# A change to a kernel

A Trainium2 kernel in raw Bass. Each change is traced through the code before it is run; then its result is given, and at the end why.

## The inputs

The reference program's inputs, by name, type and shape:

~~~text
L0_attn_x: float32 [2, 1024, 128]
L0_attn_time_maa_x: float32 [128]
L0_attn_time_maa: float32 [4, 1, 1, 128]
L0_attn_maa_w1: float32 [128, 128]
L0_attn_maa_w2: float32 [4, 32, 128]
L0_attn_decay_w1: float32 [64, 128]
L0_attn_decay_w2: float32 [64, 128]
L0_attn_aaa_w1: float32 [16, 128]
L0_attn_aaa_w2: float32 [16, 128]
L0_attn_kkk_w1: float32 [16, 128]
L0_attn_kkk_w2: float32 [16, 128]
L0_attn_gate_w1: float32 [128, 128]
L0_attn_gate_w2: float32 [128, 128]
L0_attn_ma_w1: float32 [16, 128]
L0_attn_ma_w2: float32 [16, 128]
L0_attn_mk_w1: float32 [16, 128]
L0_attn_mk_w2: float32 [16, 128]
L0_attn_time_decay: float32 [128]
L0_attn_time_faaaa: float32 [128]
L0_attn_time_aaaaa: float32 [128]
L0_attn_time_misc_a: float32 [128]
L0_attn_time_misc_k: float32 [128]
L0_attn_Wr: float32 [128, 128]
L0_attn_Wk: float32 [128, 128]
L0_attn_Wv: float32 [128, 128]
L0_attn_Wo: float32 [128, 128]
L0_attn_ln_w: float32 [128]
L0_attn_ln_b: float32 [128]
L0_ffn_Wqkv: float32 [6, 128, 3072]
L0_ffn_q_scale: float32 [6, 64]
L0_ffn_k_scale: float32 [6, 64]
L0_ffn_Wo: float32 [6, 1024, 128]
L0_ffn_ln_g: float32 [6, 128]
L0_ffn_ln_b: float32 [6, 128]
L0_ffn_W1: float32 [6, 128, 682]
L0_ffn_b1: float32 [6, 682]
L0_ffn_W2: float32 [6, 341, 128]
L0_ffn_b2: float32 [6, 128]
~~~

## The kernel

This version passes the check below. Parts that the changes do not touch are left out, as marked.

~~~python
from collections import namedtuple
from contextlib import ExitStack
import numpy as np
import concourse.bass as bass
from concourse import mybir
from concourse.bass import ds
F32 = mybir.dt.float32
BF16 = mybir.dt.bfloat16
ALU = mybir.AluOpType
ACT = mybir.ActivationFunctionType
AX = mybir.AxisListType.X
P = 128
B, T, C = 2, 1024, 128
N = B * T
HEADS, HS = 16, 8
# ... lines 16 to 21 left out
DEPTH, DH, WINDOW = 6, 64, 32
AH = 16
INNER = AH * DH
PAIRS = AH // 2
# ... lines 26 to 29 left out
WINDOWS = P // WINDOW
QK_SCALE = 8.0
MASKED = -1e30
STREAM = DEPTH * BLOCKS
class Signal:
    def __init__(self, signals, name, per=1, credit=0):
        self.sem, self.per, self.credit = signals.semaphore(name), per, credit
    def after(self, turn, part=None):
        return (turn + self.credit) * self.per + (self.per if part is None else part)
class PhaseSignals(ExitStack):
# ... lines 40 to 42 left out
    def semaphore(self, name):
# ... lines 44 to 46 left out
        sem = self.semaphore(name)
# ... lines 48 to 65 left out
V_MAAX, V_MAA, V_DECAY, V_AAAAA, V_MISCA, V_MISCK, V_FAAAA, V_LNW, V_LNB, V_ONE, V_YEPS, V_LNEPS, V_FLOOR, V_NFLOOR, V_NAAAAA = \
# ... lines 67 to 70 left out
def build_projections(nc, a, t, loads, banks, v_dram, v_rep, xx, mix):
    with PhaseSignals(nc) as sems, ExitStack() as ctx:
        def sig(name, **kw):
            return Signal(sems, name, **kw)
# ... lines 75 to 84 left out
        xx_made, mix_made, lo_made, gt_made = sig("xx_made", per=1), sig("mix_made"), sig("lo_made"), sig("gt_made")
        h1_made, h2_made, k_made = sig("h1_made", per=2), sig("h2_made", per=2), sig("k_made")
        xm_scaled = [sig(f"xm_scaled{g}") for g in range(4)]
        xm_made = [sig(f"xm_made{g}") for g in range(4)]
        r_made, v_made, g_made, z_made = sig("r_made"), sig("v_made"), sig("g_made"), sig("z_made", per=2)
        a_made, ma_made, mk_made, kk_made = sig("a_made", per=2), sig("ma_made"), sig("mk_made"), sig("kk_made")
        gain_step, k_gained, summed = sig("gain_step", per=2), sig("k_gained"), sig("w_summed")
# ... lines 92 to 126 left out
        def _(sp):
# ... lines 128 to 131 left out
            for j in range(GROUPS):
                sp.wait_ge(v_made.sem, j + 1)
                sp.dma_start(v_dram[:, g_of[j]], t["v"][:, g_of[j]]).then_inc(v_stored.sem, 16)
                if j == 0:
                    sp.wait_ge(v_stored.sem, 16)
                    for h in range(HEADS):
                        rows = slice(HS * h, HS * (h + 1))
                        sp.dma_start(v_rep[rows, :, :, :].rearrange("p i l c -> p i (l c)"),
                                     v_dram[rows, g_of[0]].unsqueeze(0).to_broadcast([HS, HS, GROUP])).then_inc(v_copied.sem, 16)
# ... lines 141 to 157 left out
        def _(dve):
            dve.wait_ge(loaded_first.sem, 16 * len(FIRST_LOADS))
            nc.vector.tensor_scalar(vecs[:, V_NAAAAA:V_NAAAAA + 1], vecs[:, V_AAAAA:V_AAAAA + 1], -1.0, None, ALU.mult).then_inc(negated.sem, 1)
            for s in range(B):
                at, n = SEQ_CHUNKS * s, (CHUNK - 1) * CHUNKS + SEQ_CHUNKS * s
                nc.vector.tensor_scalar(xx[:, at:at + 1], xT[:, at:at + 1], -1.0, None, ALU.mult).then_inc(xx_made.sem, 1)
                nc.vector.tensor_tensor(xx[:, at + 1:at + SEQ_CHUNKS], xT[:, n:n + SEQ_CHUNKS - 1], xT[:, at + 1:at + SEQ_CHUNKS],
                                        ALU.subtract).then_inc(xx_made.sem, 1)
            for j in range(GROUPS):
                at, end = max(GROUP * j, CHUNKS), GROUP * (j + 1)
                nc.vector.tensor_tensor(xx[:, at:end], xT[:, at - CHUNKS:end - CHUNKS], xT[:, at:end], ALU.subtract).then_inc(xx_made.sem, 1)
# ... lines 169 to 226 left out
        def _(act):
# ... lines 228 to 239 left out
            for name, j in order:
                if name in ("a", "g2"):
                    act.wait_ge(done[name].sem, j + 1)
                if name == "a":
                    act.wait_ge(done["lo"].sem, GROUPS)
                    act.wait_ge(negated.sem, 1)
                    nc.scalar.activation(t["a"][:, g_of[j]], bank("a", j)[:, :], ACT.Sigmoid, bias=vecs[:, V_AAAAA:V_AAAAA + 1]).then_inc(a_made.sem, 1)
                    nc.scalar.activation(unheld[:, g_of[j]], bank("a", j)[:, :], ACT.Sigmoid, scale=-1.0,
                                         bias=vecs[:, V_NAAAAA:V_NAAAAA + 1]).then_inc(a_made.sem, 1)
# ... lines 249 to 260 left out
                for out, (r0, r1), func, column in outs:
                    bias = 0.0 if column is None else vecs[r0:r1, column:column + 1]
                    nc.scalar.activation(out[r0:r1, cols(out, j)], bank(name, j)[r0:r1, :], func, bias=bias).then_inc(made.sem, 1)
def build_steps(nc, a, sems, ctx, t, banks, v_dram, v_rep, state, y, zy, x_mid, x):
    def sig(name, **kw):
        return Signal(sems, name, **kw)
# ... lines 267 to 269 left out
    RATE = float(np.exp(-0.5))
# ... lines 271 to 283 left out
    soft, gain_made, growth_made, decay_made, decay_again = sig("soft", per=3), sig("gain_made"), sig("growth_made"), sig("decay_made"), sig("decay_again")
    kk_unit, kk_gated = sig("kk_unit"), sig("kk_gated")
    a_made, b_made, r_made, k_made = sig("a_step_made"), sig("b_step_made"), sig("r_step_made"), sig("k_step_made")
    v_copied = sig("v_copied", per=16 * HEADS)
# ... lines 288 to 293 left out
    s_copied, y_product, y_read, ended = sig("s_copied"), sig("y_product"), sig("y_read", per=2), sig("scan_ended")
# ... lines 295 to 316 left out
        sig(n) for n in ("stat_made", "mv_made", "ln_log", "ln_made", "normed", "mid_turned", "x_copied"))
# ... lines 318 to 324 left out
    def step(tile, l):
        return tile[:, CHUNKS * l:CHUNKS * (l + 1)].unsqueeze(1).to_broadcast([P, HS, CHUNKS])
# ... lines 327 to 332 left out
    def in_heads(ap, n):
        return ap.unsqueeze(2).to_broadcast([P, n, HEADS_IN, HS])
    def head_mask(n):
        return t["quadmask"][:, :].unsqueeze(1).unsqueeze(3).to_broadcast([P, n, HEADS_IN, HS])
# ... lines 337 to 349 left out
    def sync(sp):
        for j in range(1, GROUPS):
            if j >= 2:
                sp.wait_ge(vk_added.sem, STEPS * (j - 1))
            for h in range(HEADS):
                part = slice(HS * h, HS * (h + 1))
                sp.dma_start(vk[j % 2][part, :, :, :].rearrange("p i l c -> p i (l c)"),
                             v_dram[part, g_of[j]].unsqueeze(0).to_broadcast([HS, HS, GROUP])).then_inc(v_copied.sem, 16)
# ... lines 358 to 361 left out
    def scalar(act):
# ... lines 363 to 367 left out
        def absolutes(j):
# ... lines 369 to 371 left out
            nc.scalar.activation(relu_z[:, :], z, ACT.Relu, scale=-1.0).then_inc(z_relu.sem, 1)
            nc.scalar.activation(z, z, ACT.Abs).then_inc(z_abs.sem, 1)
            act.wait_ge(z_abs.sem, j + 1)
            nc.scalar.activation(z, z, ACT.Exp, scale=-1.0).then_inc(z_exp.sem, 1)
        def log_z(j):
# ... lines 377 to 379 left out
            nc.scalar.activation(Z_BANK[:, :], t["z"][:, g_of[j]], ACT.Ln, bias=vecs[:, V_ONE:V_ONE + 1]).then_inc(z_log.sem, 1)
        def inverse_norm(j):
            act.wait_ge(ss_product.sem, j + 1)
            nc.scalar.activation(KK_BANK[:, :], KK_BANK[:, :], ACT.Relu, bias=vecs[:, V_NFLOOR:V_NFLOOR + 1]).then_inc(kk_floor.sem, 1)
            act.wait_ge(kk_floor.sem, j + 1)
            nc.scalar.activation(KK_BANK[:, :], KK_BANK[:, :], ACT.Ln, bias=vecs[:, V_FLOOR:V_FLOOR + 1]).then_inc(kk_log.sem, 1)
            act.wait_ge(kk_log.sem, j + 1)
            nc.scalar.activation(KK_BANK[:, :], KK_BANK[:, :], ACT.Exp, scale=-0.5).then_inc(kk_norm.sem, 1)
        def decays(j):
            nc.scalar.activation(decay[:, CHUNKS + GROUP * j:CHUNKS + GROUP * (j + 1)], t["w"][:, g_of[j]], ACT.Exp,
                                 scale=-RATE).then_inc(decay_made.sem, 1)
        def key_gain(j):
            act.wait_ge(soft.sem, soft.after(j))
            nc.scalar.activation(Z_BANK[:, :], Z_BANK[:, :], ACT.Exp).then_inc(gain_made.sem, 1)
        def growths(j):
            act.wait_ge(k_made.sem, j + 1)
            nc.scalar.activation(Z_BANK[:, :], t["w"][:, g_of[j]], ACT.Exp, scale=RATE).then_inc(growth_made.sem, 1)
        def decays_again(j):
            act.wait_ge(b_made.sem, j + 1)
            nc.scalar.activation(Z_BANK[:, :], t["w"][:, g_of[j]], ACT.Exp, scale=-RATE).then_inc(decay_again.sem, 1)
# ... lines 400 to 407 left out
        def read_y(l):
            act.wait_ge(y_product.sem, y_product.after(l))
            out = y[:, :].rearrange("p (c l) -> p l c", l=CHUNK)[:, l:l + 1, :]
            nc.scalar.activation(out, Y_BANKS[l % 2][:, 0:CHUNKS].unsqueeze(1), ACT.Copy).then_inc(y_read.sem, 1)
            out = zy.rearrange("p s (c l) -> p l s c", l=CHUNK)[:, l:l + 1, :, :]
            nc.scalar.activation(out, Y_BANKS[l % 2][:, CHUNKS:2 * CHUNKS].rearrange("p (s c) -> p s c", s=B).unsqueeze(1),
# ... lines 414 to 420 left out
        def shift_bonus(j):
            act.wait_ge(bonus_made.sem, GROUPS)
            out = bonus[:, g_of[j]]
            nc.scalar.activation(out, out, ACT.Identity, bias=vecs[:, V_LNB:V_LNB + 1]).then_inc(bonus_shifted.sem, 1)
# ... lines 425 to 427 left out
        def inverse_y(j):
            act.wait_ge(var_product.sem, place(j) + 1)
            nc.scalar.activation(ysq[:, g_of[j]], VAR_BANKS[place(j) % 2][:, :], ACT.Ln, scale=1.0 / HS,
                                 bias=vecs[:, V_YEPS:V_YEPS + 1]).then_inc(y_log.sem, 1)
            act.wait_ge(y_log.sem, place(j) + 1)
            nc.scalar.activation(ysq[:, g_of[j]], ysq[:, g_of[j]], ACT.Exp, scale=-0.5).then_inc(y_recip.sem, 1)
        def inverse_ln(j):
            var = ln_mv[:, PER * j:PER * (j + 1), 1]
            act.wait_ge(mv_made.sem, PER * (place(j) + 1))
            nc.scalar.activation(var, var, ACT.Ln, bias=vecs[:, V_LNEPS:V_LNEPS + 1]).then_inc(ln_log.sem, 1)
            act.wait_ge(ln_log.sem, place(j) + 1)
            nc.scalar.activation(var, var, ACT.Exp, scale=-0.5).then_inc(ln_made.sem, 1)
# ... lines 440 to 485 left out
    def vector(dve):
# ... lines 487 to 490 left out
        nc.vector.tensor_copy(rows(S_BANKS[1][:, :]), t["rowmask"][:, :].unsqueeze(2).to_broadcast([P, HS, CHUNKS])).then_inc(s_set.sem, 1)
# ... lines 492 to 499 left out
        def soft_growth(j):
            dve.wait_ge(soft.sem, soft.after(j, 2))
            nc.vector.scalar_tensor_tensor(out=Z_BANK[:, :], in0=t["w"][:, g_of[j]], scalar=RATE, in1=Z_BANK[:, :],
                                           op0=ALU.mult, op1=ALU.subtract).then_inc(soft.sem, 1)
# ... lines 504 to 569 left out
        last = decay[:, N:N + CHUNKS].unsqueeze(1).to_broadcast([P, HS, CHUNKS])
# ... lines 571 to 647 left out
        def norm_x(j):
            dve.wait_ge(ln_made.sem, place(j) + 1)
            for n in range(PER * j, PER * (j + 1)):
                nc.vector.tensor_scalar(x_mid[:, n, :], x_tok[:, n, :], ln_mv[:, n, 0:1], ln_mv[:, n, 1:2],
                                        ALU.subtract, ALU.mult).then_inc(normed.sem, 1)
# ... lines 653 to 897 left out
PT = PAIR * P
RING = WINDOW + PAIR * P
V_SLOTS = 4
QUARTERS = PAIRS // 2
LAYER_WIDTHS = (("wqkv", 3 * INNER), ("wo", INNER), ("w1", 2 * FF), ("w2", len(FF_PARTS) * C), ("qk_gain", 4 * DH))
def build_stream(nc, a, sems, ctx, banks, x, x_mid, early, mixed, out):
    def sb(name, shape, dt=F32):
        return ctx.enter_context(nc.sbuf_tensor(name, list(shape), dt))
    def sig(name, per=1, credit=2):
        return Signal(sems, name, per, credit)
    def two(name, shape):
        return [sb(f"{name}{u}", shape) for u in range(2)]
    ident, masks_f, spread_f, norm_gb, eps, b1, b2, tables, spread16, mask16, centring, mean_ones, floor, minus_floor = (
        early[n] for n in ("ident", "mask_f", "spread_f", "norm_gb", "eps", "b1", "b2", "tables", "spread16", "mask16", "centring", "mean_ones",
                           "floor", "minus_floor"))
    xf = sb("xf", (P, N))
    wqkv, wo, w1, w2, qk_gain = ((early[name], sb(f"{name}_1", (P, width))) for name, width in LAYER_WIDTHS)
    gains, v_tok = two("gains", (P, 4, DH)), [sb(f"v_tok{u}", (P, INNER)) for u in range(V_SLOTS)]
    squares = sb("squares", (P, 2 * INNER))
    rot = sb("rot", (P, 3, 2 * INNER))
    turned, qk, rnorm = rot[:, 1, :], (rot[:, 0, :], rot[:, 2, :]), two("rnorm", (P, 2 * AH))
    q_T, k_T = sb("q_T", (P, PAIRS, P)), sb("k_T", (P, PAIRS, RING))
    v_shift = two("v_shift", (P, INNER))
    probs, p_T = two("probs", (P, PAIRS, 2, DH)), two("p_T", (P, 2, AH, WINDOW))
    p_blocks = sb("p_blocks", (P, 2, AH, WINDOW))
    o_T = sb("o_T", (P, PAIRS, PT))
    peak, total = two("peak", (P, 2, PAIRS)), two("total", (P, AH))
    xm = sb("xm", (P, B, T + 1))
    cent_sq, rstd, xn, xn_T = (sb(n, (P, PT)) for n in ("cent_sq", "rstd", "xn", "xn_T"))
    gate_T, ff_T = sb("gate_T", (P, len(FF_PARTS), PT)), sb("ff_T", (P, len(FF_PARTS), PT))
    CONSTS = 9
    const_loaded, masks_made = sig("const_loaded", credit=0), sig("masks_made", credit=0)
    LAYER_LOADS = 5
    w_loaded = sig("w_loaded", per=16 * LAYER_LOADS, credit=0)
    cleared = sig("cleared", credit=0)
    CLEARED = 2
    cleared_early = sig("cleared_early", credit=0)
    CLEARED_EARLY = 3
    x_ready = sig("x_ready", per=2, credit=BLOCK_PAIRS)
    gains_made = sig("gains_made")
    qk_product, v_product, squared = sig("qk_product", per=4), sig("st_v_product", per=2), sig("squared", per=4)
    rotated, rot_added, ss_made, above_floor = sig("rotated", per=4), sig("rot_added", per=4), sig("ss_made", per=2), sig("above_floor")
# ... lines 940 to 946 stand in the diff
    cent_squared, var_product, var_log, rstd_made = sig("cent_squared"), sig("st_var_product"), sig("var_log"), sig("rstd_made")
    x_normed, xnT_made = sig("x_normed"), sig("xnT_made")
    gate_product, gate_made, a_product = sig("up_gate_product", per=2), sig("gate_made", per=3), sig("up_a_product", per=2)
    ff_made, y2_product = sig("ff_made", per=3), sig("y2_product")
    Q_BANKS, K_BANKS, V_BANKS, FF_BANK = (banks[1], banks[2]), (banks[0], banks[1]), (banks[2], banks[0]), banks[3]
    QK_BANKS = Q_BANKS + K_BANKS
    S_BANKS, T_BANKS = (banks[4], banks[5]), (banks[6], banks[7])
    LAST = STREAM - 1
    LAST_PAIR = LAST // PAIR
    LAST_S_BANKS, BESIDE_FF_BANK, FINAL_BANKS = (banks[0], banks[1]), banks[2], S_BANKS
    FINAL_PARTS = ((0, 4), (4, 8), (8, 12), (12, 14), (14, 16))
    final_stats, final_mv = sb("fi_stats", (P, BLOCKS, 6)), sb("fi_mv", (P, BLOCKS, 2))
    f_turned, f_added, f_counted, f_gathered, f_log, f_inverted, f_normed, f_stored = (
        sig(n, credit=0) for n in ("fi_turned", "fi_added", "fi_counted", "fi_gathered", "fi_log", "fi_inverted", "fi_normed", "fi_stored"))
    def s_banks(n):
        return LAST_S_BANKS if n == LAST else S_BANKS
    def o_banks(n):
        return T_BANKS if n == LAST - 1 else s_banks(n)
    def ff_bank(m):
        return BESIDE_FF_BANK if m == LAST_PAIR - 1 else FF_BANK
    def layer_cols(tile, n, width, at=0, size=None):
        return tile[(n // BLOCKS) % 2][:, at:at + (width if size is None else size)]
    def by_head(ap):
        return ap.rearrange("p (h d) -> p h d", d=DH)
    def shifted_tokens(buf, n, count):
        s, t0 = (n % BLOCKS) // SEQ_BLOCKS, P * (n % SEQ_BLOCKS)
        return buf[:, s, t0:t0 + count]
    def halves(buf, m):
        s, t0 = (PAIR * m % BLOCKS) // SEQ_BLOCKS, P * (PAIR * m % SEQ_BLOCKS)
        return [(slice(0, 64), buf[0:64, s, t0:t0 + PT]), (slice(64, P), buf[64:P, s, t0 + 1:t0 + 1 + PT])]
    def ring_at(n):
        return WINDOW + P * (n % 2)
    def stream(turn):
        for n in range(STREAM):
            def at(lag, stage, *which):
                if 0 <= n - lag < STREAM:
                    stage(n - lag, *which)
            def pair(lag, stage, *which):
                if 0 <= n - lag < STREAM and (n - lag) % PAIR == PAIR - 1:
                    stage((n - lag) // PAIR, *which)
            turn(at, pair)
    def load_layer(sp, layer, slot):
        for tile, name, width in ((wqkv, "wqkv", 3 * INNER), (wo, "wo", INNER), (w1, "w1", 2 * FF), (w2, "w2", len(FF_PARTS) * C)):
            sp.dma_start(tile[slot][:, :], a[name][ds(layer, 1), :, :].rearrange("l p n -> p (l n)")).then_inc(w_loaded.sem, 16)
        sp.dma_start(qk_gain[slot][:, :], a["qk_gain"][ds(layer, 1), :].to_broadcast([P, 4 * DH])).then_inc(w_loaded.sem, 16)
# ... lines 992 to 998 left out
    def sync(sp):
        def place_v(n):
# ... lines 1001 to 1004 left out
            sp.dma_start(v_shift[u][WINDOW:P, :], tok[0:P - WINDOW, :]).then_inc(v_placed.sem, 16)
            sp.dma_start(v_shift[u][0:WINDOW, :], last[P - WINDOW:P, :]).then_inc(v_placed.sem, 16)
        def place_p(n):
            sp.wait_ge(p_turned.sem, p_turned.after(n))
            sp.wait_ge(o_product.sem, o_product.after(n - 2))
            sp.wait_ge(p_placed.sem, p_placed.after(n - 1))
            for w in range(WINDOWS):
                for half in range(2):
                    row = DH * (w // 2) + WINDOW * half
                    sp.dma_start(p_T[n % 2][row:row + WINDOW, w % 2, :, :], p_blocks[WINDOW * w:WINDOW * (w + 1), half, :, :]).then_inc(p_placed.sem, 16)
# ... lines 1015 to 1019 left out
        for s in (v_placed, p_placed):
            sp.sem_inc(s.sem, s.credit * s.per)
# ... lines 1022 to 1047 left out
    def gpsimd(pool):
        for s in (gains_made, rot_added, qk_made, halo_made, p_normed):
            pool.sem_inc(s.sem, s.credit * s.per)
# ... lines 1051 to 1054 left out
        nc.gpsimd.tensor_tensor(out=centring[:, :], in0=ident[:, :], in1=mean_ones[:, :], op=ALU.subtract).then_inc(masks_made.sem, 1)
        pool.wait_ge(*mixed)
        def table_gains(n):
            pool.wait_ge(w_loaded.sem, w_loaded.after(n // BLOCKS))
            pool.wait_ge(rotated.sem, rotated.after(n - 2))
            nc.gpsimd.tensor_tensor(out=gains[n % 2][:, :, :].rearrange("p f d -> p (f d)"),
                                    in0=tables[:, ds(n % SEQ_BLOCKS, 1), :].rearrange("p n c -> p (n c)"),
                                    in1=layer_cols(qk_gain, n, 4 * DH), op=ALU.mult).then_inc(gains_made.sem, 1)
        def add_turned(n, i):
            part = slice(INNER * i, INNER * (i + 1))
            pool.wait_ge(rotated.sem, rotated.after(n, 2 * (i + 1)))
            half = DH // 2
# ... lines 1067 to 1070 left out
        def unit(n, i):
# ... lines 1072 to 1074 left out
            nc.gpsimd.tensor_tensor(out=by_head(qk[u][:, half]), in0=by_head(qk[u][:, half]),
                                    in1=rnorm[u][:, AH * i:AH * (i + 1)].unsqueeze(2).to_broadcast([P, AH, DH]),
                                    op=ALU.mult).then_inc(qk_made.sem, 1)
        def halo(n):
            if n % 2 == 0:
                pool.wait_ge(kT_made.sem, kT_made.after(n - 1))
                pool.wait_ge(s_product.sem, s_product.after(n - 2))
                if n % SEQ_BLOCKS:
                    nc.gpsimd.tensor_copy(k_T[:, :, 0:WINDOW], k_T[:, :, RING - WINDOW:RING]).then_inc(halo_made.sem, 1)
                else:
                    nc.gpsimd.memset(k_T[:, :, 0:WINDOW], 0.0).then_inc(halo_made.sem, 1)
        def unit_probs(n):
            u = n % 2
            pr = probs[u][:, :, :, :].rearrange("p a b d -> p (a b) d")
            pool.wait_ge(total_made.sem, total_made.after(n))
            nc.gpsimd.tensor_tensor(out=pr, in0=pr, in1=total[u][:, :].unsqueeze(2).to_broadcast([P, AH, DH]),
                                    op=ALU.mult).then_inc(p_normed.sem, 1)
# ... lines 1092 to 1097 left out
            at(2, unit_probs)
            at(0, add_turned, 1)
        stream(turn)
        halo(LAST - 1)
        unit(LAST, 0)
        unit(LAST, 1)
        unit_probs(LAST - 1)
        unit_probs(LAST)
    def tensor(pe):
        for s in (qk_product, v_product, q_turned, k_turned, s_product, o_product, y_product, cent_product,
                  var_product, gate_product, a_product, y2_product):
            pe.sem_inc(s.sem, s.credit * s.per)
        pe.wait_ge(masks_made.sem, 3)
        pe.wait_ge(cleared.sem, CLEARED)
        pe.wait_ge(*mixed)
        def project_qk(n, i):
            if i == 0:
                pe.wait_ge(x_ready.sem, x_ready.after(n // PAIR - BLOCK_PAIRS))
                pe.wait_ge(w_loaded.sem, w_loaded.after(n // BLOCKS))
                pe.wait_ge(rotated.sem, rotated.after(n - 1))
            if i == 1:
                pe.wait_ge(v_read.sem, v_read.after(n - 1, 1))
            if i == 2:
                pe.wait_ge(v_read.sem, v_read.after(n - 1))
            if i == 3:
                pe.wait_ge(rotated.sem, rotated.after(n, 1))
            nc.tensor.matmul(QK_BANKS[i][:, :], shifted_tokens(x, n, P), layer_cols(wqkv, n, 3 * INNER, 512 * i, 512),
                             start=True, stop=True).then_inc(qk_product.sem, 1)
        def project_v(n, i):
            pe.wait_ge(rotated.sem, rotated.after(n, 2 + i))
            nc.tensor.matmul(V_BANKS[i][:, :], shifted_tokens(x, n, P), layer_cols(wqkv, n, 3 * INNER, 2 * INNER + 512 * i, 512),
                             start=True, stop=True).then_inc(v_product.sem, 1)
        def transposes(outs, turned, source, read, n):
            for i in range(PAIRS):
                if i % 4 == 0:
                    pe.wait_ge(read.sem, read.after(n, i // 4 + 1))
                mm = nc.tensor.transpose(outs[i // 4][:, P * (i % 4):P * (i % 4 + 1)], source[:, P * i:P * (i + 1)], ident[:, :])
                if i % 4 == 3:
                    mm.then_inc(turned.sem, 1)
        def turn_q(n):
            pe.wait_ge(qk_made.sem, qk_made.after(n, 1))
            if n == LAST:
# ... lines 1140 to 1145 stand in the diff
            transposes(T_BANKS, k_turned, qk[n % 2][:, INNER:2 * INNER], kT_made, n - 1)
        def masks(n):
            mask = mask16[:, ds(0 if n % SEQ_BLOCKS == 0 else 1, 1), :]
            for p in range(2):
                rows = slice(DH * p, DH * (p + 1))
                pe.wait_ge(qT_made.sem, qT_made.after(n, p + 1))
                nc.tensor.matmul(s_banks(n)[p][:, :].rearrange("p (a k) -> p a k", a=PAIRS), spread16[rows, :],
                                 mask[rows].to_broadcast([DH, PAIRS, 2 * WINDOW]), start=True, stop=False, skip_group_check=True)
        def scores(n, q):
            if q == 0:
                pe.wait_ge(kT_made.sem, kT_made.after(n))
                pe.wait_ge(halo_made.sem, halo_made.after(n // 2))
            for a_ in (2 * q, 2 * q + 1):
                for w in range(WINDOWS):
                    for p in range(2):
                        at, rows = WINDOW * w, slice(DH * p, DH * (p + 1))
                        keys = ring_at(n) - WINDOW + at
                        mm = nc.tensor.matmul(s_banks(n)[p][at:at + WINDOW, 2 * WINDOW * a_:2 * WINDOW * (a_ + 1)],
                                              q_T[rows, a_, at:at + WINDOW], k_T[rows, a_, keys:keys + 2 * WINDOW],
                                              start=False, stop=True, skip_group_check=True)
            if q == QUARTERS - 1:
                mm.then_inc(s_product.sem, 1)
        def outputs(n, q):
# ... lines 1169 to 1178 stand in the diff
            for a_ in (2 * q, 2 * q + 1):
                for turn_ in range(2):
                    v = v_tok[n % V_SLOTS] if turn_ else v_shift[n % 2]
                    for g in range(2):
                        for p in range(2):
                            rows, head = slice(DH * g, DH * (g + 1)), 2 * a_ + p
                            at = DH * a_ + WINDOW * turn_
                            mm = nc.tensor.matmul(o_banks(n)[g][DH * p:DH * (p + 1), at:at + WINDOW], v[rows, DH * head:DH * (head + 1)],
                                                  p_T[n % 2][rows, turn_, head, :], start=True, stop=True, skip_group_check=True)
            if q == QUARTERS - 1:
                mm.then_inc(o_product.sem, 1)
        def project_o(m, h):
            n = PAIR * m
            if h == 0:
                pe.wait_ge(oT_made.sem, oT_made.after(n + 1))
                if m == LAST_PAIR - 1:
                    pe.wait_ge(v_read.sem, v_read.after(LAST))
                elif m == LAST_PAIR:
                    pe.wait_ge(x_ready.sem, x_ready.after(m - 2))
                else:
                    pe.wait_ge(x_ready.sem, x_ready.after(m - 1))
            for i in range(PAIRS // 2 * h, PAIRS // 2 * (h + 1)):
                mm = nc.tensor.matmul(ff_bank(m)[:, 0:PT], layer_cols(wo, n, INNER, C * i, C), o_T[:, i, :],
                                      start=(i == 0), stop=(i == PAIRS - 1))
            if h == 1:
                mm.then_inc(y_product.sem, 1)
        def centres(m):
            pe.wait_ge(xm_made.sem, xm_made.after(m))
            nc.tensor.matmul(ff_bank(m)[:, 0:PT], centring[:, :], shifted_tokens(xm, PAIR * m, PT), start=True, stop=True).then_inc(cent_product.sem, 1)
        def variances(m):
            pe.wait_ge(cent_squared.sem, cent_squared.after(m))
            nc.tensor.matmul(ff_bank(m)[:, PT:2 * PT], mean_ones[:, :], cent_sq[:, :], start=True, stop=True).then_inc(var_product.sem, 1)
        def up(m, parts, at, made):
            for j, i in enumerate(parts):
                f0, size = FF_PARTS[i]
                mm = nc.tensor.matmul(ff_bank(m)[0:size, PT * j:PT * (j + 1)], layer_cols(w1, PAIR * m, 2 * FF, at + f0, size), xn_T[:, :],
                                      start=True, stop=True)
            mm.then_inc(made.sem, 1)
        def up_gate_full(m):
            pe.wait_ge(xnT_made.sem, xnT_made.after(m))
            up(m, (0, 1), FF, gate_product)
        def up_gate_tail(m):
# ... lines 1221 to 1308 left out
        down(m - 1)
        up_gate_full(m)
        up_gate_tail(m)
        up_a_full(m)
        final_turn(3)
        up_a_tail(m)
        down(m)
        final_turn(4)
    def scalar(act):
        for s in (squared, above_floor, rnorm_log, rnorm_made, v_read, qT_made, kT_made, exp_made, oT_made,
                  cent_squared, var_log, rstd_made, xnT_made, gate_made):
            act.sem_inc(s.sem, s.credit * s.per)
        act.wait_ge(const_loaded.sem, 16 * CONSTS)
        act.wait_ge(cleared.sem, CLEARED)
        act.wait_ge(cleared_early.sem, CLEARED_EARLY)
        act.wait_ge(*mixed)
        def square(n, i):
            act.wait_ge(ss_made.sem, ss_made.after(n - 1, i // 2 + 1))
            act.wait_ge(qk_product.sem, qk_product.after(n, i + 1))
            nc.scalar.activation(squares[:, 512 * i:512 * (i + 1)], QK_BANKS[i][:, :], ACT.Square).then_inc(squared.sem, 1)
        def inverse_norms(n):
            r = rnorm[n % 2][:, :]
            act.wait_ge(ss_made.sem, ss_made.after(n))
            nc.scalar.activation(r, r, ACT.Relu, bias=minus_floor[:, :]).then_inc(above_floor.sem, 1)
            act.wait_ge(above_floor.sem, above_floor.after(n))
            nc.scalar.activation(r, r, ACT.Ln, bias=floor[:, :]).then_inc(rnorm_log.sem, 1)
            act.wait_ge(rnorm_log.sem, rnorm_log.after(n))
            nc.scalar.activation(r, r, ACT.Exp, scale=-0.5).then_inc(rnorm_made.sem, 1)
        def read_v(n, i):
            act.wait_ge(o_product.sem, o_product.after(n - V_SLOTS))
            act.wait_ge(v_placed.sem, v_placed.after(n - V_SLOTS + 1))
            act.wait_ge(v_product.sem, v_product.after(n, i + 1))
            nc.scalar.activation(v_tok[n % V_SLOTS][:, 512 * i:512 * (i + 1)], V_BANKS[i][:, :], ACT.Copy).then_inc(v_read.sem, 1)
        def read_q(n):
            act.wait_ge(s_product.sem, s_product.after(n - 1))
            for i in range(2):
                act.wait_ge(q_turned.sem, q_turned.after(n, i + 1))
                nc.scalar.activation(q_T[:, 4 * i:4 * i + 4, :].rearrange("p a t -> p (a t)"), s_banks(n)[i][:, :], ACT.Copy).then_inc(qT_made.sem, 1)
        def read_k(n):
            act.wait_ge(s_product.sem, s_product.after(n - 1))
            for i in range(2):
                act.wait_ge(k_turned.sem, k_turned.after(n, i + 1))
# ... lines 1351 to 1359 stand in the diff
            at = P * (n % PAIR)
            for g in range(2):
                nc.scalar.activation(o_T[:, :, at + DH * g:at + DH * (g + 1)], o_banks(n)[g][:, :].rearrange("p (a t) -> p a t", t=DH),
                                     ACT.Copy).then_inc(oT_made.sem, 1)
        def square_cent(m):
            act.wait_ge(cent_product.sem, cent_product.after(m))
            act.wait_ge(var_product.sem, var_product.after(m - 1))
            nc.scalar.activation(cent_sq[:, :], ff_bank(m)[:, 0:PT], ACT.Square).then_inc(cent_squared.sem, 1)
        def inverse_sigma(m):
            act.wait_ge(var_product.sem, var_product.after(m))
            act.wait_ge(x_normed.sem, x_normed.after(m - 1))
            nc.scalar.activation(rstd[:, :], ff_bank(m)[:, PT:2 * PT], ACT.Ln, bias=eps[:, :]).then_inc(var_log.sem, 1)
            act.wait_ge(var_log.sem, var_log.after(m))
            nc.scalar.activation(rstd[:, :], rstd[:, :], ACT.Exp, scale=-0.5).then_inc(rstd_made.sem, 1)
        def affine(m):
            act.wait_ge(x_normed.sem, x_normed.after(m))
            act.wait_ge(a_product.sem, a_product.after(m - 1))
            layer = m // BLOCK_PAIRS
            nc.scalar.activation(xn_T[:, :], xn[:, :], ACT.Identity, scale=norm_gb[:, layer:layer + 1],
                                 bias=norm_gb[:, layer + DEPTH:layer + DEPTH + 1]).then_inc(xnT_made.sem, 1)
        def gelu(m, i):
            size, col = FF_PARTS[i][1], (m // BLOCK_PAIRS) * 2 * len(FF_PARTS) + len(FF_PARTS) + i
            act.wait_ge(gate_product.sem, gate_product.after(m, 1 + i // 2))
            act.wait_ge(ff_made.sem, ff_made.after(m - 1))
            nc.scalar.activation(gate_T[0:size, i, :], ff_bank(m)[0:size, PT * (i % 2):PT * (i % 2 + 1)], ACT.Gelu,
                                 bias=b1[0:size, col:col + 1]).then_inc(gate_made.sem, 1)
        def gelu_full(m):
            gelu(m, 0)
            gelu(m, 1)
        def gelu_tail(m):
            gelu(m, 2)
        def logs_and_exps(m):
            nc.scalar.preload_act_table_set("natural_log_exp_and_others")
        def turn(at, pair):
            at(2, read_k)
            pair(6, gelu_tail)
            at(2, read_q)
            at(1, read_v, 1)
            at(0, square, 0)
            pair(5, inverse_sigma)
            pair(6, logs_and_exps)
            at(0, square, 1)
# ... lines 1402 to 1411 left out
        def final_inverse(part, n0, n1):
            var = final_mv[:, n0:n1, 1]
            act.wait_ge(f_gathered.sem, n1)
            nc.scalar.activation(var, var, ACT.Ln, bias=eps[:, :]).then_inc(f_log.sem, 1)
            act.wait_ge(f_log.sem, part + 1)
            nc.scalar.activation(var, var, ACT.Exp, scale=-0.5).then_inc(f_inverted.sem, 1)
# ... lines 1418 to 1437 left out
        gelu_full(m - 1)
        gelu_tail(m - 1)
        logs_and_exps(m - 1)
        square_cent(m)
        inverse_sigma(m)
        final_inverse(0, 0, 12)
        affine(m)
        gelu_full(m)
        gelu_tail(m)
        logs_and_exps(m)
        final_inverse(1, 12, 14)
        final_inverse(2, 14, 16)
    def vector(dve):
        for tile, value in ((mean_ones, 1.0 / C), (floor, NORM_FLOOR ** 2), (minus_floor, -NORM_FLOOR ** 2)):
            nc.vector.memset(tile[:, :], value).then_inc(cleared_early.sem, 1)
        dve.wait_ge(*mixed)
        for tile in (xm[64:P, :, 0:1], v_tok[V_SLOTS - 1][P - WINDOW:P, :]):
            nc.vector.memset(tile, 0.0).then_inc(cleared.sem, 1)
        for s in (x_ready, rotated, ss_made, peak_made, shifted, total_made, p_turned, xm_made, x_normed, ff_made):
            dve.sem_inc(s.sem, s.credit * s.per)
        dve.wait_ge(const_loaded.sem, 16 * CONSTS)
        dve.wait_ge(cleared.sem, CLEARED)
        dve.wait_ge(cleared_early.sem, CLEARED_EARLY)
        def rotate(n, i):
            u = n % 2
            dve.wait_ge(squared.sem, squared.after(n, i + 1))
            if i == 0:
                dve.wait_ge(gains_made.sem, gains_made.after(n))
                dve.wait_ge(q_turned.sem, q_turned.after(n - 2))
            if i == 2:
                dve.wait_ge(k_turned.sem, k_turned.after(n - 2))
            if i % 2 == 0:
                dve.wait_ge(rot_added.sem, rot_added.after(n - 1, 2 * (i // 2 + 1)))
            cols, src = slice(512 * i, 512 * (i + 1)), by_head(QK_BANKS[i][:, :])
            both = rot[:, u:u + 2, cols].rearrange("p f (h d) -> p f h d", d=DH)
            pair_of_gains = gains[u][:, 2 * (i // 2):2 * (i // 2) + 2, :]
            nc.vector.tensor_tensor(both, src.unsqueeze(1).to_broadcast([P, 2, 8, DH]), pair_of_gains.unsqueeze(2).to_broadcast([P, 2, 8, DH]),
                                    ALU.mult).then_inc(rotated.sem, 1)
        def norms(n, h):
            dve.wait_ge(squared.sem, squared.after(n, 2 * h + 2))
            dve.wait_ge(qk_made.sem, qk_made.after(n - 2))
# ... lines 1479 to 1499 stand in the diff
            dve.wait_ge(p_normed.sem, p_normed.after(n))
            dve.wait_ge(p_placed.sem, p_placed.after(n - 1))
            nc.vector.transpose(p_blocks[:, :, :, :], probs[n % 2][:, :, :, :].rearrange("t a p (g k) -> t g (a p) k", k=WINDOW)).then_inc(p_turned.sem, 1)
        def add_attention(m):
            dve.wait_ge(y_product.sem, y_product.after(m))
            for (rows, to), (_, old) in zip(halves(xm, m), halves(x, m)):
                nc.vector.tensor_tensor(to, ff_bank(m)[rows, 0:PT], old, ALU.add).then_inc(xm_made.sem, 1)
        def norm_x(m):
            dve.wait_ge(rstd_made.sem, rstd_made.after(m))
            dve.wait_ge(xnT_made.sem, xnT_made.after(m - 1))
            nc.vector.tensor_tensor(xn[:, :], ff_bank(m)[:, 0:PT], rstd[:, :], ALU.mult).then_inc(x_normed.sem, 1)
        def gated(m, i):
            size, col = FF_PARTS[i][1], (m // BLOCK_PAIRS) * 2 * len(FF_PARTS) + i
            dve.wait_ge(a_product.sem, a_product.after(m, 1 + i // 2))
            dve.wait_ge(gate_made.sem, gate_made.after(m, i + 1))
            dve.wait_ge(y2_product.sem, y2_product.after(m - 1))
            nc.vector.scalar_tensor_tensor(out=ff_T[0:size, i, :], in0=ff_bank(m)[0:size, PT * (i % 2):PT * (i % 2 + 1)],
                                           scalar=b1[0:size, col:col + 1], in1=gate_T[0:size, i, :],
                                           op0=ALU.add, op1=ALU.mult).then_inc(ff_made.sem, 1)
        def gated_full(m):
            gated(m, 0)
            gated(m, 1)
        def gated_tail(m):
            gated(m, 2)
        def add_ffn(m):
            layer = m // BLOCK_PAIRS
            dve.wait_ge(y2_product.sem, y2_product.after(m))
            if layer < DEPTH - 1:
                outs = [to for _, to in halves(x, m)]
            else:
                t0 = PT * (m % BLOCK_PAIRS)
                outs = [xf[0:64, t0:t0 + PT], xf[64:P, t0:t0 + PT]]
            for to, (rows, mid) in zip(outs, halves(xm, m)):
                nc.vector.scalar_tensor_tensor(out=to, in0=ff_bank(m)[rows, 0:PT], scalar=b2[rows, layer:layer + 1], in1=mid,
                                               op0=ALU.add, op1=ALU.add).then_inc(x_ready.sem, 1)
        def turn(at, pair):
            at(3, turn_p)
            pair(6, gated_full)
            at(0, rotate, 0)
            pair(5, norm_x)
            pair(6, gated_tail)
# ... lines 1541 to 1562 left out
        def final_norm(part, n0, n1):
            dve.wait_ge(f_inverted.sem, part + 1)
            for n in range(n0, n1):
                nc.vector.tensor_scalar(x_mid[:, n, :], x_mid[:, n, :], final_mv[:, n, 0:1], final_mv[:, n, 1:2],
                                        ALU.subtract, ALU.mult).then_inc(f_normed.sem, 1)
# ... lines 1568 to 1600 left out
def early_tiles(sb):
    e = {"ident": sb("st_ident", (P, P)), "mask_f": sb("masks_f", (P, 2 * 2 * WINDOW)), "spread_f": sb("mask_spread_f", (P, P)),
         "norm_gb": sb("norm_gb", (P, 2 * DEPTH)), "eps": sb("eps", (P, 1)), "b1": sb("b1", (P, DEPTH * 2 * len(FF_PARTS))), "b2": sb("b2", (P, DEPTH)),
         "tables": sb("tables", (P, SEQ_BLOCKS, 4 * DH)), "spread16": sb("mask_spread16", (P, P), BF16), "mask16": sb("mask16", (P, 2, 2 * WINDOW), BF16),
# ... lines 1605 to 1652 left out
def layouts(L):
# ... lines 1654 to 1674 left out
    out["w_g2"] = np.ascontiguousarray(asn("L0_attn_gate_w2"))
    w = np.zeros((P, P), f)
    w[:, 0:64], w[:, AAA_AT:AAA_AT + 16], w[:, MA_AT:MA_AT + 16] = (asn("L0_attn_" + n).T for n in ("decay_w1", "aaa_w1", "ma_w1"))
    out["w_xwa"] = w
    w = np.zeros((P, P), f)
    w[0:64], w[AAA_AT:AAA_AT + 16], w[MA_AT:MA_AT + 16] = (asn("L0_attn_" + n) for n in ("decay_w2", "aaa_w2", "ma_w2"))
    out["w_second"] = w
    w = np.zeros((P, 64), f)
    w[:, 0:16], w[:, MK_AT:MK_AT + 16] = (asn("L0_attn_" + n).T for n in ("kkk_w1", "mk_w1"))
    out["w_xk"] = w
    w = np.zeros((64, P), f)
    w[0:16], w[MK_AT:MK_AT + 16] = (asn("L0_attn_" + n) for n in ("kkk_w2", "mk_w2"))
    out["w_xk2"] = w
    head, row = np.arange(P) // HS, np.arange(P) % HS
    same = head[:, None] == head[None, :]
    out["headones"] = same.astype(f)
    out["collect"] = np.concatenate([(same & (row == i)[None, :]).astype(f) for i in range(HS)], 1)
    out["quadmask"] = (head[:, None] % (HEADS // 4) == np.arange(HEADS // 4)[None, :]).astype(f)
    out["rowmask"] = (row[:, None] == np.arange(HS)[None, :]).astype(f)
    return out
def stream_layouts(L):
    f = np.float32
    out = {}
    def asn(name):
        return np.asarray(L["L0_ffn_" + name])
    out["wqkv"] = np.ascontiguousarray(asn("Wqkv"))
    wo = asn("Wo").reshape(DEPTH, PAIRS, P, C).transpose(0, 2, 1, 3)
    out["wo"] = np.ascontiguousarray(wo.reshape(DEPTH, P, INNER))
    out["w1"] = np.ascontiguousarray(asn("W1"))
    w2 = np.zeros((DEPTH, len(FF_PARTS) * P, C), f)
    w2[:, 0:FF] = asn("W2")
    out["w2"] = np.ascontiguousarray(w2.reshape(DEPTH, len(FF_PARTS), P, C).transpose(0, 2, 1, 3).reshape(DEPTH, P, len(FF_PARTS) * C))
    b1 = np.zeros((DEPTH, 2, len(FF_PARTS) * P), f)
    b1[:, :, 0:FF] = asn("b1").reshape(DEPTH, 2, FF)
    out["b1"] = np.ascontiguousarray(b1.reshape(DEPTH * 2 * len(FF_PARTS), P).T)
    out["b2"] = np.ascontiguousarray(asn("b2").T)
    qs, ks = asn("q_scale"), asn("k_scale")
    out["qk_gain"] = np.ascontiguousarray(np.concatenate([qs, qs, ks, ks], 1))
    out["norm_gb"] = np.ascontiguousarray(np.concatenate([asn("ln_g"), asn("ln_b")], 0).T)
    ar = np.arange(0, DH, 2, dtype=f)
    freqs = np.arange(T, dtype=f)[:, None] * (f(1.0) / f(10000.0) ** (ar / f(DH)))[None, :]
    base = (ar + f(0.4 * DH)) / f(1.4 * DH)
# ... lines 1717 to 1723 stand in the diff
    out["tables"] = np.ascontiguousarray(tab.reshape(SEQ_BLOCKS, P, 4 * DH).transpose(1, 0, 2))
    i, j = np.arange(WINDOW)[:, None], np.arange(2 * WINDOW)[None, :]
    mask = np.zeros((2, 2, WINDOW, 2, 2 * WINDOW), f)
    mask[:, 0] = np.where((j >= i) & (j <= i + WINDOW), 0.0, MASKED)[:, None, :]
    mask[:, 1, :, 0, 0:WINDOW] = MASKED
    out["mask"] = np.ascontiguousarray(mask.reshape(P, -1))
    own, first = np.tile(np.eye(WINDOW, dtype=f), (1, WINDOWS)), np.eye(WINDOW, P, dtype=f)
    out["mask_spread"] = np.concatenate([own, first, own, first], 0)
    out["eps"] = np.full((P, 1), LN_EPS, f)
    return out
def kernel(**inputs):
    from concourse import bacc
    from concourse.bass_utils import run_bass_kernel_spmd
    arrays = {**layouts(inputs), **stream_layouts(inputs)}
    nc = bacc.Bacc("TRN2", target_bir_lowering=False, num_devices=1)
    a = {name: nc.dram_tensor(f"in_{name}", list(v.shape), mybir.dt.from_np(v.dtype), kind="ExternalInput").ap()
         for name, v in arrays.items()}
    out = nc.dram_tensor("out", [N, C], F32, kind="ExternalOutput").ap()
    build_program(nc, a, out)
    r = run_bass_kernel_spmd(nc, [{f"in_{name}": v for name, v in arrays.items()}], core_ids=[0])
    return r.results[0]["out"].reshape(B, T, C)
~~~

## The check

Each version is built for the chip and then run in the instruction-level simulator with its race detector on. The run must end, and the outputs must be finite and agree with the reference within bounds. A version can fail by a data race, a semaphore race, a deadlock, NaN or inf, wrong values, a read of memory that it has not written, or a refusal by the build. The simulator fills memory that was never written with NaN and refuses most reads of bytes that still belong to an earlier tile. The race detector takes semaphore waits and drains, with what follows from them, as order. Queue order serves between TensorE's matmuls and transposes, except in the row-tile case below; on another engine it does not order a compute instruction's write after an earlier compute instruction's read, whatever the distance. It also counts as data races, when nothing orders them, two engines on one PSUM bank and 32-partition quadrant, reads included; two matmuls from different row tiles of one tiling mode into one bank and quadrant; and two Pool instructions in which different Q7 cores both read or both write the same 16 partitions, the cores being counted from each operand's start partition. A wait on an engine's compute instruction covers its earlier compute instructions. Most reads of SBUF or PSUM bytes last written under another tensor's name are refused, padding included.

## Change 1, to the kernel above

~~~diff
--- before.py
+++ after.py
@@ -940,7 +940,7 @@
     rnorm_log, rnorm_made, qk_made, v_read = sig("rnorm_log"), sig("rnorm_made"), sig("qk_made", per=2), sig("v_read", per=2)
     v_placed, p_placed = sig("v_placed", per=2 * 16), sig("p_placed", per=2 * WINDOWS * 16)
     q_turned, qT_made, k_turned, kT_made, halo_made = sig("q_turned", per=2), sig("qT_made", per=2), sig("k_turned", per=2), sig("kT_made", per=2), sig("halo_made")
-    s_product, peak_made, shifted, exp_made = sig("s_product"), sig("peak_made", per=2), sig("shifted", per=2), sig("exp_made")
+    s_product, peak_made, shifted, exp_made = sig("s_product"), sig("peak_made", per=2), sig("shifted"), sig("exp_made", per=2)
     total_made, p_normed, p_turned = sig("total_made", per=2), sig("p_normed"), sig("p_turned")
     o_product, oT_made = sig("st_o_product", credit=V_SLOTS), sig("oT_made", per=2)
     y_product, xm_made, cent_product = sig("st_y_product"), sig("xm_made", per=2), sig("cent_product")
@@ -1140,6 +1140,7 @@
                 pe.wait_ge(rotated.sem, rotated.after(n))
                 transposes(s_banks(n), q_turned, qk[n % 2][:, 0:INNER], v_read, n)
             else:
+                pe.wait_ge(exp_made.sem, exp_made.after(n - 1, 1))
                 transposes(S_BANKS, q_turned, qk[n % 2][:, 0:INNER], oT_made, n - 2)
         def turn_k(n):
             pe.wait_ge(qk_made.sem, qk_made.after(n, 2))
@@ -1169,10 +1170,12 @@
             if q == 0:
                 if n < LAST - 1:
                     pe.wait_ge(shifted.sem, shifted.after(n + 1))
+                    pe.wait_ge(exp_made.sem, exp_made.after(n + 1, 1))
                 elif n == LAST - 1:
                     pe.wait_ge(kT_made.sem, kT_made.after(LAST))
                 else:
                     pe.wait_ge(shifted.sem, shifted.after(n))
+                    pe.wait_ge(exp_made.sem, exp_made.after(n, 1))
                 pe.wait_ge(v_read.sem, v_read.after(n))
                 pe.wait_ge(v_placed.sem, v_placed.after(n))
                 pe.wait_ge(p_placed.sem, p_placed.after(n))
@@ -1351,9 +1354,17 @@
                 nc.scalar.activation(k_T[:, 4 * i:4 * i + 4, ring_at(n):ring_at(n) + P],
                                      T_BANKS[i][:, :].rearrange("p (a t) -> p a t", a=4), ACT.Copy).then_inc(kT_made.sem, 1)
         def exponent(n):
+            u = n % 2
+            act.wait_ge(peak_made.sem, peak_made.after(n, 1))
+            act.wait_ge(p_turned.sem, p_turned.after(n - 2))
+            act.wait_ge(p_normed.sem, p_normed.after(n - 2))
+            for a_ in range(PAIRS):
+                head = nc.scalar.activation(probs[u][:, a_, 1, :], s_banks(n)[1][:, 2 * WINDOW * a_:2 * WINDOW * (a_ + 1)], ACT.Exp,
+                                            bias=peak[u][:, 1, a_:a_ + 1], accum_out=total[u][:, 2 * a_ + 1:2 * a_ + 2])
+            head.then_inc(exp_made.sem, 1)
             act.wait_ge(shifted.sem, shifted.after(n))
-            pr = probs[n % 2][:, :, :, :].rearrange("p a b d -> p (a b d)")
-            nc.scalar.activation(pr, pr, ACT.Exp, scale=QK_SCALE).then_inc(exp_made.sem, 1)
+            pr = probs[u][:, :, 0, :]
+            nc.scalar.activation(pr, pr, ACT.Exp).then_inc(exp_made.sem, 1)
         def read_o(n):
             act.wait_ge(y_product.sem, y_product.after(n // PAIR - 1))
             act.wait_ge(o_product.sem, o_product.after(n))
@@ -1479,21 +1490,21 @@
             nc.vector.reduce_sum(rnorm[n % 2][:, AH * h:AH * (h + 1)], by_head(squares[:, INNER * h:INNER * (h + 1)]), AX).then_inc(ss_made.sem, 1)
         def peaks(n):
             dve.wait_ge(s_product.sem, s_product.after(n))
-            for p in range(2):
+            dve.wait_ge(exp_made.sem, exp_made.after(n - 2, 1))
+            for p in (1, 0):
                 s = s_banks(n)[p][:, :].rearrange("p (a k) -> p a k", a=PAIRS)
-                nc.vector.reduce_max(peak[n % 2][:, p, :], s, AX).then_inc(peak_made.sem, 1)
+                nc.vector.tensor_reduce(peak[n % 2][:, p, :], s, AX, ALU.max, negate=(p == 1)).then_inc(peak_made.sem, 1)
         def shifts(n):
             dve.wait_ge(p_turned.sem, p_turned.after(n - 2))
-            for p in range(2):
-                s = s_banks(n)[p][:, :].rearrange("p (a k) -> p a k", a=PAIRS)
-                dve.wait_ge(peak_made.sem, peak_made.after(n, p + 1))
-                nc.vector.tensor_tensor(probs[n % 2][:, :, p, :], s, peak[n % 2][:, p, :].unsqueeze(2).to_broadcast([P, PAIRS, DH]),
-                                        ALU.subtract).then_inc(shifted.sem, 1)
+            dve.wait_ge(peak_made.sem, peak_made.after(n))
+            s = s_banks(n)[0][:, :].rearrange("p (a k) -> p a k", a=PAIRS)
+            nc.vector.tensor_tensor(probs[n % 2][:, :, 0, :], s, peak[n % 2][:, 0, :].unsqueeze(2).to_broadcast([P, PAIRS, DH]),
+                                    ALU.subtract).then_inc(shifted.sem, 1)
         def totals(n):
             u = n % 2
             dve.wait_ge(exp_made.sem, exp_made.after(n))
             dve.wait_ge(p_normed.sem, p_normed.after(n - 2))
-            nc.vector.reduce_sum(total[u][:, :], probs[u][:, :, :, :].rearrange("p a b d -> p (a b) d"), AX).then_inc(total_made.sem, 1)
+            nc.vector.reduce_sum(total[u][:, :].rearrange("p (a b) -> p b a", b=2)[:, 0, :], probs[u][:, :, 0, :], AX).then_inc(total_made.sem, 1)
             dve.wait_ge(total_made.sem, total_made.after(n, 1))
             nc.vector.reciprocal(total[u][:, :], total[u][:, :]).then_inc(total_made.sem, 1)
         def turn_p(n):
@@ -1717,7 +1728,7 @@
     scale = base[None, :] ** ((np.arange(T, dtype=f) - T // 2) / f(WINDOW // 2))[:, None]
     cos, sin = np.cos(freqs), np.sin(freqs)
     parts = []
-    for s in (scale, f(1.0) / scale):
+    for s in (f(QK_SCALE) * scale, f(1.0) / scale):
         parts += [np.concatenate([cos * s, cos * s], 1), np.concatenate([sin * s, -sin * s], 1)]
     tab = np.stack(parts, 1).astype(f).reshape(SEQ_BLOCKS, P, 2, 2, DH)
     tab[1::2] = tab[1::2, :, :, ::-1].copy()
~~~

### Trace

1. Inventory, in diff order.
 - Signals: `shifted` per 2→1, `exp_made` per 1→2.
 - `turn_q`: one added wait on `exp_made.after(n - 1, 1)`.
 - `outputs`: waits on `exp_made` part 1 of n+1, or of LAST.
 - `exponent`: eight ACT Exps per block from `s_banks(n)[1]` into `probs[u][:, a_, 1, :]`, with bias `peak[u][:, 1, a_]` and `accum_out` into odd columns of `total[u]`; then one Exp over the b=0 half, no scale.
 - `peaks`: added wait, order (1, 0), p=1 negated.
 - `shifts`: only p=0.
 - `totals`: sum of even columns only.
 - `tables`: the first scale multiplied by `QK_SCALE`.

2. Semaphore counts. ACT credits `exp_made` with 2·2=4 and DVE credits `shifted` with 2. For n=0, `exponent` raises `exp_made` to 5 and then 6; `exp_made.after(0,1)`=5 and `after(0)`=6. For n=10 the values are 25 and 26, and `after(10,1)`=12·2+1=25. `shifted.after(10)`=13, and DVE has given 2+11=13. The early waits `exp_made.after(-2,1)`=1 and `after(-1,1)`=3 are met by the credit of 4. `peaks` still gives 2 per block, and `totals` still gives 2. Each semaphore has one incrementing engine in the printed lines.

3. Is the `peak` half used the right one? `peaks` runs p=1 first, so `peak_made.after(n, 1)` means the negated p=1 peak is written. `shifts` waits `peak_made.after(n)`, both halves, then subtracts `peak[:,0,:]`, which is not negated (`negate=(p == 1)`). Signs agree: ACT computes `func(scale * in + bias)` = exp(s − max), as the Trainium skill's page "ScalarE: Activation LUTs" gives it.

4. Can ACT and DVE meet in one PSUM bank? With n < LAST, ACT reads banks[5]. After the first reduce DVE reads only banks[4], for the p=0 peak and the shift. ACT starts only after that first reduce. For LAST the pair is banks[0] (DVE) and banks[1] (ACT). Disjoint banks throughout.

5. Can PE overwrite banks[5] while ACT reads it? The writers after scores(n) are outputs(n−1), then turn_q(n+1). `outputs(n-1)` now waits `exp_made.after(n, 1)`, whose increment sits on the eighth Exp; a wait on an engine's instruction covers the earlier seven. turn_q(n+1) carries the same wait. At the end: outputs(LAST−2) waits the head Exps of LAST−1. outputs(LAST−1) goes to `T_BANKS`, so it needs none. outputs(LAST) writes banks[0] and [1] and waits `exp_made.after(n, 1)` for LAST. turn_q(LAST) skips the new wait but writes banks[0]/[1], which no block before LAST exponentiates. `FINAL_BANKS` are the S banks, whose last score reader (LAST−1) precedes outputs(LAST−2). Covered.

6. ACT's new writes. `probs[u]` b=1 was last touched for n−2 by unit_probs (Pool) and turn_p (DVE); ACT waits `p_normed.after(n - 2)` and `p_turned.after(n - 2)`. `total[u]` odd columns: the n−2 reader is unit_probs, covered by `p_normed`; the n−2 reciprocal comes before it through `total_made`. The b=0 half is written by shifts(n) after `p_turned.after(n - 2)`, and p_turned(n−2) itself follows p_normed(n−2).

7. Is `peak[u]` overwritten under a reader? The p=1 half is read by ACT for n−2: `dve.wait_ge(exp_made.sem, exp_made.after(n - 2, 1))`. The p=0 half is read by shifts(n−2) on the same DVE, where queue order is no cover for a write after a read. peaks(n) waits s_product(n); scores(n) follow turn_q(n), which waits oT_made(n−2), which follows outputs(n−2), which waits `shifted.after(n-1)`, later than shifts(n−2). For LAST, turn_q waits `rotated` and `v_read` instead, but PE issued outputs(LAST−3), with its wait on `shifted.after(LAST-2)`, earlier. The PE order of that tail is only partly printed, but the exp wait adds to it: head Exps of LAST−2 are waited, while shifts(LAST−2) itself rests on PE having passed outputs(LAST−3), the unchanged route.

8. totals. The output view `p (a b) -> p b a`, index 0, is [P, 8] with columns 2a, and the input is [P, 8, 64] reduced to [P, 8]. ACT filled columns 2a+1. Head order in unit_probs is `p (a b) d`, so index 2a+p. `exp_made.after(n)` covers both Exp groups, so the reciprocal reads 16 written columns. `total_made.after(n, 1)` orders the even sums. No unwritten byte is read.

9. Values. Formerly exp(8·(s−max)). Now q carries 8: `for s in (f(QK_SCALE) * scale, ...)` puts it in table entries 0 and 1, and rotate uses `gains[u][:, 2 * (i // 2):...]`, so i=0,1 (q) get 0:2. k gets 2:4 unscaled. Does the norm cancel the 8? `square` reads `QK_BANKS` before the gains, so rnorm is unchanged. The mask is −1e30 and no longer times 8; exp of it is still 0. The parity swap on `tab[1::2]` is on the last axis of pairs and scales both members alike. The result matches.

10. Operands. The bias is [P,1] fp32 SBUF, the input [P,64] of PSUM fp32 (a bank of 512 holds 8·64), the accumulator [P,1] SBUF. `tensor_reduce` with `AX, ALU.max, negate=` is a DVE reduce along the free axis; its argument order is not shown, and the Trainium skill does not say.

11. Could the new PE waits deadlock? turn_q's wait adds nothing, since oT_made(n−2) already follows outputs(n−2), which holds the same exp wait. outputs(n) is the real one: ACT must reach exponent(n+1) before read_o(n). turn_p runs at lag 3 and unit_probs at lag 2, so exponent sits at lag 2 and read_o at lag 3 or more; in turn t these are exponent(t−2) and read_o(t−3). Their order within ACT's turn, and PE's order of outputs against project_qk, stand in lines left out. ACT's printed part shows square(t,0) and square(t,1) ahead, needing project_qk(t,0) and (t,1) before PE stalls. PE already waited there for shifts(t−2), behind rotate(t,0) on DVE, and for p_placed(t−3), so outputs stand after project_qk(t,0) at least. No cycle can be formed from the printed lines; the risk remains open.

12. Inner waits of exponent: `p_turned.after(n - 2)` was already implied by shifted(n), and `p_normed` precedes it. peaks(n) waiting exp of n−2 looks two blocks back. Neither closes a loop.

13. Weighing. Counts, signs, columns and scale agree. The riskiest new access is ACT's read of banks[5] against PE's outputs, closed by `exp_made.after(n + 1, 1)` in `outputs`. The only residue is a hang through unseen stage order. The forecast is that the version should pass.

Verdict before the run: it passes the check (chance of passing: 83 in 100).

### Result

The version passed the check. It also gave the right result on a Trainium2 chip.

## Why change 1 passed

A near version failed with a data race:

~~~text
PsumBankConflict: PSUM bank conflict (core 0): PE WRITE(bank5) and the earlier Activation READ(bank5) both use PSUM bank 5, partitions 0-31, and nothing orders them: the earlier instruction is Activation instruction #279 and engine PE is only synchronized with Activation instructions through #270.
Prior Instruction I-2827 : ACT Activation out=[dt.float32@probs0_set+960:[[1024, 128], [1, 64]], dt.float32@total0_set+15:[[16, 128], [1, 1]]] in=[dt.float32@bank5_set+448:[[512, 128], [1, 64]], dt.float32@peak0_set+15:[[16, 128], [1, 1]], 1, 0] func=ActivationFunctionType.Exp  update:S[exp_made]++1
[cut]
~~~

From that version to this one:

~~~diff
--- before.py
+++ after.py
@@ -1141,4 +1141,5 @@
                 transposes(s_banks(n), q_turned, qk[n % 2][:, 0:INNER], v_read, n)
             else:
+                pe.wait_ge(exp_made.sem, exp_made.after(n - 1, 1))
                 transposes(S_BANKS, q_turned, qk[n % 2][:, 0:INNER], oT_made, n - 2)
         def turn_k(n):
~~~

The easiest place to break was block 1. `exponent(0)` now has ACT read `s_banks(0)[1]`, bank 5, eight times. `turn_q(1)` then transposes into the same `S_BANKS`. Its older wait, `oT_made` for n − 2, asks for (−1 + 2)·2 + 2 = 4, exactly the credit, so it holds back nothing. The guard in `outputs(n)` covers block n + 1 and no `outputs(-1)` exists. Only `pe.wait_ge(exp_made.sem, exp_made.after(n - 1, 1))` in `turn_q` orders the pair: for n = 1 it asks for (0 + 2)·2 + 1 = 5, credit 4 plus block 0's head group. From block 2 on, `oT_made` follows `outputs(n - 2)`, which holds the same wait.

The near version lacks that line. Its message names ACT's Exp on `bank5_set+448`, `peak0_set+15` and `total0_set+15`: a_ = 7, since 64·7 = 448, 8 + 7 = 15 and 2·7 + 1 = 15, in an even block. The PE write is not named; it is likely `turn_q(1)`. The passing kernel had DVE as bank 5's reader there; likely the `rotated` chain, through later DVE work, protected it, but the stage order is left out.

The message and the check's bank rule decide the case; the Trainium skill's PSUM page calls the collision a hardware error.

The trace in hindsight. The forecast was right. Step 5 decided it: it pairs `turn_q(n+1)` with the exponent of block n and notes that it "carries the same wait". Step 11 is false: "turn_q's wait adds nothing, since oT_made(n−2) already follows outputs(n−2)". For n = 1 there is no such `outputs`; `oT_made.after(-1)` is 4, met by the credit, and the near version raced without the new wait. Step 13 therefore names only the `outputs` wait as the closing line and misses the one that the near run shows is needed. Step 11's deadlock argument rested on left-out stage order, and step 7's tail partly did; the pass settles the hang. It also settles step 10's doubt over the `tensor_reduce` argument order.

To carry over. When PSUM reads move to another engine and a wait on an earlier block seems to guard the next write, evaluate that wait for the first blocks: where its value equals the initial credit, it orders nothing, and unless other waits already order the pair, a direct wait or another chain of waits is needed.
